# A change to a kernel

A Trainium2 kernel in raw Bass. Each change is traced through the code before it is run; then its result is given, and at the end why.

## The inputs

From the reference program:

~~~python
kernel_name = 'mk_seq_postln_d1_jaxref_r8_310f0e'
~~~

The reference program's inputs, by name, type and shape:

~~~text
L0_attn_x: float32 [16, 512, 128]
L0_attn_Wq: float32 [128, 128]
L0_attn_Wk: float32 [128, 128]
L0_attn_Wv: float32 [128, 128]
L0_attn_Wo: float32 [128, 128]
L0_attn_G1: float32 [128, 8]
L0_attn_G2: float32 [8, 128]
L0_attn_gamma: float32 [128]
L0_attn_beta: float32 [128]
L0_attn_theta: float32 [16, 1, 8]
L0_ffn_router_w: float32 [8, 128]
L0_ffn_rg: float32 [8, 128, 512]
L0_ffn_ru: float32 [8, 128, 512]
L0_ffn_rd: float32 [8, 512, 128]
L0_ffn_sg: float32 [128, 1024]
L0_ffn_su: float32 [128, 1024]
L0_ffn_sd: float32 [1024, 128]
~~~

## The kernel

This version passes the check below. Parts that the changes do not touch are left out, as marked.

~~~python
import concourse.bass as bass
from concourse import mybir
from contextlib import ExitStack
f32 = mybir.dt.float32
f32r = mybir.dt.float32r
bf16 = mybir.dt.bfloat16
i32 = mybir.dt.int32
u32 = mybir.dt.uint32
ALU = mybir.AluOpType
ACT = mybir.ActivationFunctionType
AX = mybir.AxisListType
P = 128
D = 128
B, S = 16, 512
NC = S // P
T = 64
NS = S // T - 1
H, HD = 16, 8
E, FR, FS = 8, 512, 1024
CAP = int(1.25 * B * S / E)
SLOTS = E * CAP
RW = D + 2
NT = B * S
# ... lines 24 to 30 stand in the diff
EPS_RMS = 2.0 ** -23
FAR = 16384.0
TWO_PI = [6.28125, 0.0019350051879882812, 3.01991598e-07]
MAGIC = 12582912.0
PI_IN = 3.1415925
def build(nc, x, wqk, wvg, g1t, g2, wo, gamma, beta, theta, rwt, rg, ru, rd, sg, su, sd, out):
# ... lines 37 to 39 left out
    with ctx:
# ... lines 41 to 46 left out
        x1_d = nc.dram_tensor("x1_rows", [B, P, NC * D], f32, kind="Internal").ap()
        weight_d = nc.dram_tensor("weights", [B, P, 2 * NC], f32, kind="Internal").ap()
        ident = sb("ident", [P, P])
        causal = sb("causal", [P, T])
        before = sb("before", [P, P], bf16)
# ... lines 52 to 81 left out
        QM = sb("QM", [P, 2, 2, 2, 8, P])
# ... lines 83 to 93 left out
        x1 = sb("x1", [P, 2, NC, RW])
# ... lines 95 to 123 left out
        xs = empty[:, 0:2 * S].rearrange("p (i c d) -> p i c d", i=2, c=NC)
# ... lines 125 to 135 left out
        x1t = flat(QM)[:, 48 * P:52 * P].rearrange("p (c d) -> p c d", c=NC)
        y3 = [y2] + [flat(QM)[:, P * i:P * (i + 4)].rearrange("p (c d) -> p c d", c=NC) for i in (56, 60)]
        x1a = flat(QM)[:, 52 * P:56 * P].rearrange("p (c d) -> p c d", c=NC)
# ... lines 139 to 148 left out
        banks = [ctx.enter_context(nc.psum_tensor(f"bank{i}", [P, 512], f32)) for i in range(6)]
        PB, OB, SBK, GB, UB = banks[0:2], banks[2], banks[3], banks[4], banks[5]
        EB = [EB2[:, 0], EB2[:, 1], GB, UB]
# ... lines 152 to 166 left out
        pe_dn = sem("shared_down")
        a_x1h = sem("x1hi_ready"); v_x1l = sem("x1lo_ready"); a_sf = sem("shared_silu"); v_h = sem("shared_hidden"); v_xs = sem("shared_added")
# ... lines 169 to 180 left out
        sp_x1 = sem("sums_stored"); sp_rt = sem("route_stored"); xs_free = sem("sums_kept"); rt_free = sem("route_kept"); sp_woke = sem("sync_woke")
# ... lines 182 to 187 left out
        m_x1 = sem("m_x1_loaded"); m_x1a = sem("m_x1_to_add_loaded"); m_x1T = sem("m_x1_transposed"); m_a = sem("m_x1T_ready")
        m_z = sem("m_sums"); m_s = sem("m_shift"); sp_x1b = sem("x1_stored")
        m_bn = sem("m_stats"); m_ag = sem("m_moments"); m_ve = sem("m_variance_eps"); m_r = sem("m_rstd"); m_o = sem("m_normed")
        m_woke_v = sem("m_vector_woke"); m_woke_g = sem("m_gpsimd_woke")
        def need(eng, s, value):
            if not isinstance(value, int) or value > 0:
                eng.wait_ge(s, value)
        def hold(eng, s, value, woke):
            if not isinstance(value, int) or value > 0:
                eng.wait_ge(s, value)
                eng.sem_inc(woke, 1)
        def last(n):
            return min(n, B - 1) if isinstance(n, int) else n
        def within(b, lo, hi):
            return not isinstance(b, int) or lo <= b <= hi
        def stage1(eng, step):
            for b in (-1, 0, 1, 2):
                step(b, b % 2)
# ... lines 206 to 219 stand in the diff
            with eng.Fori(1, 3) as i:
                for k in (0, 1):
                    step(i * 2 + k, k)
            for e in (6, 7):
# ... lines 224 to 233 stand in the diff
            sp.dma_start(xin[:, 0], x_v[0]).then_inc(ld_x, 16)
            for dst, src in [(sq[:, 0], wqk), (sq[:, 1, 0:D], wvg), (g1t_s, g1t), (g2_s, g2), (wo_s[:], wo),
                             (theta_s[:], theta), (rwt_s[:], rwt),
                             (gam[:], gamma.rearrange("(o d) -> o d", o=1).broadcast_to([P, D])),
                             (bet[:], beta.rearrange("(o d) -> o d", o=1).broadcast_to([P, D]))]:
                sp.dma_start(dst, src).then_inc(ld_w, 16)
# ... lines 240 to 245 left out
            sp.sem_inc(xs_free, 2)
            sp.sem_inc(rt_free, 2)
            fill_r = yd_d.rearrange("(b p j) d -> b p j d", b=B, p=P)
            def step(b, par):
                if within(b, 0, B - 1):
                    sp.dma_start(fill_r[b], zeros[:].unsqueeze(1).broadcast_to([P, 2 * NT // (B * P), D])).then_inc(y_fill, 16)
                if within(b, 0, 13):
                    hold(sp, ld_x, 16 * (b + 2), sp_woke)
# ... lines 254 to 264 stand in the diff
                    hold(sp, sp_x1, 16 * (q + 1), sp_woke)
                    sp.sem_inc(xs_free, 1)
                if within(b, -1, 14):
                    if isinstance(b, int) and b == -1:
                        sp.wait_ge(c_pool, 25)
                    hold(sp, v_qk, 4 * b + 6, sp_woke)
                    for g2 in (0, 1):
                        hold(sp, pe_E, 8 * b + 4 * g2 + 4, sp_woke)
# ... lines 273 to 276 left out
                if within(b, 2, B + 1):
                    hold(sp, v_wts, b - 1, sp_woke)
                    sp.dma_start(weight_d[b - 2], wts[:, par]).then_inc(sp_rt, 16)
                    hold(sp, sp_rt, 16 * (b - 1), sp_woke)
                    sp.sem_inc(rt_free, 1)
            stage1(sp, step)
            sp.wait_ge(pe_av, 4 * B)
# ... lines 284 to 291 left out
            sp.wait_ge(g_sc, P * (B + 1))
# ... lines 293 to 295 left out
            def step(e, par):
                if within(e, 0, E - 2):
                    hold(sp, e_ld, 48 * (e + 1), sp_woke)
                    hold(sp, e_w, 4 * e, sp_woke)
                    hold(sp, e_dn, 3 * e, sp_woke)
                    load_weights(e + 1, 1 - par)
                if within(e, 0, E - 3):
                    hold(sp, e_ldx, 16 * (e + 2), sp_woke)
                    hold(sp, e_xT, 3 * (e + 1), sp_woke)
                    hold(sp, e_goal, e + 1, sp_woke)
                    load_rows(e + 2, par)
# ... lines 307 to 313 stand in the diff
                sp.dma_start(wts3[:, i], weight_d[m]).then_inc(m_ld[i], 16)
            def load_x1(dst, r, s):
                sp.dma_start(dst.rearrange("p c d -> p (c d)"), x1_d[r]).then_inc(s, 16)
            sp.wait_ge(e_goal, E)
            sp.wait_ge(e_xT, 3 * E)
            load_x1(x1t, FIRST_LATE, m_x1)
            load_x1(x1a, FIRST_LATE, m_x1a)
# ... lines 321 to 351 stand in the diff
        @block.gpsimd
        def _(gp):
            g = nc.gpsimd
            g.memset(zeros[:], 0.0).then_inc(c_pool, 1)
            g.memset(empty[:], 0.0).then_inc(c_pool, 1)
# ... lines 357 to 396 left out
            g.iota(x1[:, 0, :, D], [[1, NC]], base=-2 * S, channel_multiplier=NC,
                   allow_small_or_imprecise_dtypes=True).then_inc(c_pool, 1)
            g.iota(x1[:, 1, :, D], [[1, NC]], base=-S, channel_multiplier=NC,
# ... lines 400 to 406 left out
            def step(b, par):
                f = b + 1
                if within(b, 1, B):
                    need(gp, v_ve, 2 * b - 1)
                    g.tensor_tensor(rs[:], ve[:], minus_half[:, 0:NC], ALU.pow).then_inc(g_r1, 1)
                if within(b, 1, B):
# ... lines 413 to 415 left out
                if within(b, -1, 14):
                    need(gp, ld_x, 16 * (f + 1))
                    need(gp, v_ln, 8 * (f - 1))
                    g.tensor_tensor(xb[:, 1 - par], xin[:, 1 - par], bet[:].unsqueeze(1).broadcast_to([P, NC, D]),
                                    ALU.add).then_inc(g_xb, 1)
                if isinstance(b, int) and b == 0:
# ... lines 422 to 426 left out
                if within(b, 2, B + 1):
                    hold(gp, g_sc, P * (b - 1), g_woke)
                    hold(gp, v_slot, b - 1, g_woke)
                    hold(gp, v_e0, b - 1, g_woke)
                    hold(gp, v_tok, b - 1, g_woke)
                    for j in range(2 * NC):
                        g.indirect_dma_start(out=xg_d, out_offset=bass.IndirectOffsetOnAxis(ap=slot[:, par, j:j + 1], axis=0),
                                             in_=x1[:, par, j % NC, :], in_offset=None, bounds_check=SLOTS - 1,
                                             oob_is_err=False).then_inc(g_sc, 16)
            stage1(gp, step)
            gp.wait_ge(pe_vg, 2 * B)
            def split(k, kp):
                for i in (0, 1):
                    hold(gp, e_ld, 48 * (k + 1), m_woke_g)
                    g.tensor_copy(we_hi[:, kp, i], wraw[:, kp, i]).then_inc(e_w, 1)
                    need(gp, e_w, 4 * k + 2 * i + 1)
                    g.tensor_tensor(we_lo[:, kp, i], wraw[:, kp, i], we_hi[:, kp, i].bitcast(f32),
                                    ALU.subtract).then_inc(e_w, 1)
            split(0, 0)
            gp.wait_ge(y_fill, 16 * B)
            def step(e, par):
                if within(e, 0, E - 2):
                    split(e + 1, 1 - par)
                hold(gp, e_goal, e + 1, m_woke_g)
                for n, (t0, cnt) in enumerate(GROUPS):
                    hold(gp, e_y, 3 * e + n + 1, m_woke_g)
# ... lines 453 to 457 left out
            def group(g):
                for j in range(3 if within(g, 0, 4) else 1):
                    m = 3 * g + j
                    need(gp, m_ve, 2 * (m + 1))
                    need(gp, m_o, 4 * (m - 2))
                    nc.gpsimd.tensor_tensor(rs3[:, j], ve[:], minus_half[:, 0:NC], ALU.pow).then_inc(m_r, 1)
                    need(gp, m_r, m + 1)
                    nc.gpsimd.tensor_tensor(shift[:, j], minus_mean[:, j], rs3[:, j], ALU.mult).then_inc(m_s, 1)
            stage3(gp, group)
        @block.scalar
        def _(act):
# ... lines 469 to 482 left out
            def values(f, par, i):
                need(act, pe_vg, 2 * f + i + 1)
                need(act, pe_av, 4 * (f - 1))
                for c in (0, 1):
                    src = PB[i][:, 256 * c:256 * c + D].rearrange("p (j i d) -> p j i d", j=4, i=4)
                    a.activation(vp_view(par, 2 * i + c), src, ACT.Copy).then_inc(a_v, 1)
                need(act, v_y, f - 1)
# ... lines 490 to 497 stand in the diff
                    a.activation(sf[:, f % 2], GB[:], ACT.Silu).then_inc(a_sf, 1)
            def step(b, par):
                f, fp = b + 1, 1 - par
                front, core = within(b, -1, 14), within(b, 0, B - 1)
                if within(b, 1, B):
                    copy_out(b - 1, 3, 1 - par)
                if front:
                    need(act, pe_xT, f + 1)
                    need(act, pe_vg, 2 * f)
                    a.activation(xhi[:, 0], PB[0][:], ACT.Copy).then_inc(a_xhi, 1)
# ... lines 508 to 514 stand in the diff
                    silu(f, fp, 0)
                shared_silu(b, 0)
                if core:
                    copy_out(b, 0, par)
                shared_silu(b, 1)
                if front:
                    silu(f, fp, 1)
                shared_silu(b, 2)
                if core:
                    copy_out(b, 1, par)
                shared_silu(b, 3)
# ... lines 526 to 528 left out
                shared_silu(b, 4)
# ... lines 530 to 532 left out
                shared_silu(b, 5)
                if core:
                    copy_out(b, 2, par)
                shared_silu(b, 6)
                if front:
                    for i in (0, 1):
                        need(act, pe_kt, 2 * f + i + 1)
# ... lines 540 to 549 stand in the diff
            stage1(act, step)
            def step(e, par):
                def split(k, kp):
                    for i, (t0, n) in enumerate(GROUPS):
                        need(act, e_xT, 3 * k + i + 1)
                        if i == 0:
                            need(act, e_gu, 12 * (k - 1))
                        a.activation(xgT_hi[:, kp, P * t0:P * (t0 + n)], PB[(3 * kp + i) % 2][:, 0:P * n],
                                     ACT.Copy).then_inc(e_hi, 1)
                def group(n):
                    for f in range(4):
                        k = 12 * e + 4 * n + f
                        need(act, e_gt, k + 1)
                        need(act, e_h, k - 1)
                        w = P * GROUPS[n][1]
                        a.activation(sq[:, f % 2, 0:w], EB[f % 2][:, 0:w], ACT.Silu).then_inc(e_silu, 1)
# ... lines 566 to 572 left out
                if isinstance(e, int) and e == 0:
                    split(0, 0)
                group(0)
                if within(e, 0, E - 2):
                    split(e + 1, 1 - par)
                group(1)
                rows(0)
                group(2)
# ... lines 581 to 583 left out
            def group(g):
                r = EARLY + g
                def split(r, n):
                    need(act, m_x1T, n)
                    a.activation(x1T[:], PB[1][:], ACT.Copy).then_inc(m_a, 1)
                    need(act, m_a, n)
                    need(act, pe_up, 8 * r)
                    a.activation(xhi[:, 1], x1T[:], ACT.Copy).then_inc(a_x1h, 1)
                def normed(j):
                    m = 3 * g + j
                    need(act, m_s, m + 1)
                    need(act, m_st[j], 16 * g)
                    for c in range(NC):
                        a.activation(xo[:, j, c], y3[j][:, c], ACT.Identity, scale=rs3[:, j, c:c + 1],
                                     bias=shift[:, j, c:c + 1]).then_inc(m_o, 1)
                def shared_silu(f):
                    need(act, pe_gt, 8 * r + f + 1)
                    need(act, v_h, 8 * r + f - 1)
                    a.activation(sf[:, f % 2], (GB[:], EB2[:, 0])[f % 2], ACT.Silu).then_inc(a_sf, 1)
                if isinstance(g, int) and g == 0:
# ... lines 604 to 609 stand in the diff
                    shared_silu(f)
                normed(1)
                for f in (4, 5, 6, 7):
                    shared_silu(f)
                if within(g, 0, 3):
                    split(r + 1, g + 2)
                normed(2)
            stage3(act, group)
        @block.vector
        def _(dve):
# ... lines 620 to 628 left out
            link(v.tensor_reduce(cosine[:], bits[:], AX.X, ALU.add))
# ... lines 630 to 635 left out
            link(v.tensor_scalar(turns, table[:], 0.15915494309189535, phase[:, 0:1], ALU.mult, ALU.add))
            link(v.tensor_scalar(turns, turns, MAGIC, None, ALU.add))
            link(v.tensor_scalar(turns, turns, MAGIC, None, ALU.subtract))
            for part in TWO_PI:
                link(v.scalar_tensor_tensor(table[:], turns, -part, table[:], ALU.mult, ALU.add))
            link(v.tensor_scalar(table[:], table[:], phase[:, 1:2], PI_IN, ALU.add, ALU.min))
# ... lines 642 to 648 left out
            def turn(f, fp, i):
                dst = QT[:, fp, :, i] if i < 2 else KT[:, fp, i % 2]
                need(dve, a_silu, 4 * f + i + 1)
                if i == 0 and isinstance(f, int) and f == 0:
# ... lines 653 to 660 left out
            def mask(b, par, c, i):
                if within(b, 0, B - 1):
                    need(dve, pe_E, 8 * b + 2 * c + i + 1)
                    need(dve, pe_av, 4 * b + c - 1)
                    v.tensor_tensor(EM[:, c % 2, i], EB2[:, i].rearrange("p (h n) -> p h n", h=8),
                                    causal[:].unsqueeze(1).broadcast_to([P, 8, T]), ALU.mult).then_inc(v_mask, 1)
                    k = 2 * c + i
                    if k < NS:
                        need(dve, pe_S, NS * b + k + 1)
# ... lines 670 to 677 stand in the diff
                    need(dve, pe_up, n + 1)
                    if f == 0:
                        need(dve, pe_dn, q)
                    v.tensor_tensor(hs[:, f], sf[:, f % 2], UB[:], ALU.mult).then_inc(v_h, 1)
            def moments(src, dst, n, s_bn, s_ag, woke):
                for c in range(NC):
                    v.bn_stats(st[:, c], src[:, c]).then_inc(s_bn, 1)
                hold(dve, s_bn, 4 * n + 4, woke)
# ... lines 686 to 688 left out
            def step(b, par):
                f, fp = b + 1, 1 - par
                front = within(b, -1, 14)
                back, route = within(b, 1, B), within(b, 2, B + 1)
                R = 9 * (b - 2)
                mask(b, par, 0, 0)
                mask(b, par, 0, 1)
                if front:
# ... lines 697 to 712 stand in the diff
                shared_hidden(b, 1)
                if front:
                    turn(f, fp, 0)
                if back:
                    need(dve, pe_wo, b)
                    need(dve, a_th, 2 * b)
                    v.scalar_tensor_tensor(y2[:].rearrange("p c d -> p (c d)"), th[:, 1 - par], 1.0, PB[0][:], ALU.add,
# ... lines 720 to 722 left out
                    v.tensor_scalar(ve[:], mv[:, :, 1], 4 * EPS, None, ALU.add).then_inc(v_ve, 1)
                mask(b, par, 2, 0)
                shared_hidden(b, 2)
                mask(b, par, 2, 1)
                shared_hidden(b, 3)
# ... lines 728 to 734 left out
                shared_hidden(b, 4)
                if route:
                    hold(dve, v_lg, b - 1, v_woke)
                    for c in range(NC):
                        v.max(m8[:, c], lg[:, c]).then_inc(v_rt, 1)
                    hold(dve, v_rt, R + 4, v_woke)
# ... lines 741 to 750 left out
                    v.tensor_tensor(mb[:], oh[:, 0:NC], oh[:, NC:2 * NC], ALU.add).then_inc(v_M, 1)
                if back:
                    for c in range(NC):
                        v.scalar_tensor_tensor(wv[:, c], y2[:, c], mv[:, c, 0:1], gam[:], ALU.subtract,
                                               ALU.mult).then_inc(v_ln, 1)
                    need(dve, v_ln, 8 * (b - 1) + 4)
                    need(dve, g_xb, b)
                    need(dve, g_r1, b)
# ... lines 759 to 764 stand in the diff
                    need(dve, v_ln, 8 * b)
                    moments(s1, mv2, 2 * (b - 1) + 1, v_bn, v_ag, v_woke)
                    v.tensor_scalar(vq[:, 0], mv2[:, :, 1], EPS, None, ALU.add).then_inc(v_M2, 1)
                    need(dve, v_M2, 3 * (b - 1) + 1)
                    v.reciprocal(vq[:, 1], vq[:, 0]).then_inc(v_M2, 1)
                    need(dve, v_M2, 3 * (b - 1) + 2)
                    v.tensor_tensor(vq[:, 1], vq[:, 1], mv2[:, :, 1], ALU.mult).then_inc(v_M2, 1)
                    need(dve, v_M2, 3 * (b - 1) + 3)
                    v.tensor_scalar(vq[:, 1], vq[:, 1], EPS_RMS, None, ALU.add).then_inc(v_ve, 1)
                mask(b, par, 3, 1)
                shared_hidden(b, 6)
                if route:
# ... lines 777 to 779 left out
                    v.tensor_tensor(slotv[:], posb, eoff[:], ALU.add).then_inc(v_pos, 1)
                    v.tensor_reduce(seen_f[:], mb[:].rearrange("p c e -> p e c"), AX.X, ALU.add).then_inc(v_P, 1)
                    need(dve, v_P, 5 * (b - 2) + 2)
                    need(dve, v_pos, b + 1)
                    v.tensor_tensor(slotv[:], slotv[:], over[:], ALU.add).then_inc(v_P, 1)
                    v.tensor_tensor(seen[:], seen[:], seen_f[:], ALU.add).then_inc(v_M, 1)
                    need(dve, v_P, 5 * (b - 2) + 3)
                    v.tensor_copy(x1[:, par, :, D + 1], ixf[:, 0]).then_inc(v_e0, 1)
# ... lines 788 to 791 left out
                    v.tensor_reduce(slotf[:], pick[:], AX.X, ALU.add).then_inc(v_P, 1)
                    need(dve, v_P, 5 * (b - 2) + 4)
                    need(dve, rt_free, b - 1)
                    v.tensor_scalar(slot[:, par], slotf[:], float(SLOTS), None, ALU.min).then_inc(v_slot, 1)
                    need(dve, a_tw, b - 1)
                    v.tensor_scalar(wts[:, par, 0:NC], tw[:], 0.5, 0.5, ALU.mult, ALU.add).then_inc(v_P, 1)
                    v.tensor_scalar(wts[:, par, NC:2 * NC], tw[:], -0.5, 0.5, ALU.mult, ALU.add).then_inc(v_wts, 1)
                if back:
# ... lines 800 to 811 stand in the diff
                    need(dve, e_ldx, 16 * (k + 1))
                    v.tensor_scalar(second[:], xg[:, kp, :, D + 1], expert[:, 0:1], float(NT), ALU.not_equal,
                                    ALU.mult).then_inc(e_ix, 1)
                    need(dve, e_ix, 3 * k + 1)
                    v.tensor_tensor(goal[:], second[:], xg[:, kp, :, D], ALU.add).then_inc(e_ix, 1)
                    v.tensor_scalar(expert[:], expert[:], 1.0, None, ALU.add).then_inc(e_ix, 1)
# ... lines 818 to 821 left out
                def split(k, kp):
                    for i, (t0, n) in enumerate(GROUPS):
                        need(dve, e_hi, 3 * k + i + 1)
                        if i == 0:
                            need(dve, e_gu, 12 * (k - 1))
                        cols = slice(P * t0, P * (t0 + n))
                        v.tensor_tensor(xgT_lo[:, kp, cols], PB[(3 * kp + i) % 2][:, 0:P * n],
                                        xgT_hi[:, kp, cols].bitcast(f32), ALU.subtract).then_inc(e_lo, 1)
                def group(n):
                    hp = (n + par) % 2
                    for f in range(4):
                        k = 12 * e + 4 * n + f
                        w = P * GROUPS[n][1]
                        need(dve, e_silu, k + 1)
                        need(dve, e_gu, k + 1)
                        if f == 0:
                            need(dve, e_dn, 3 * e + n - 1)
                        v.tensor_tensor(he[:, hp, f, 0:w], sq[:, f % 2, 0:w], EB[2 + f % 2][:, 0:w],
                                        ALU.mult).then_inc(e_h, 1)
                if isinstance(e, int) and e == 0:
                    split(0, 0)
                group(0)
                if within(e, 0, E - 2):
                    split(e + 1, 1 - par)
                group(1)
                group(2)
            stage2(dve, step)
            def group(g):
                r = EARLY + g
                def weighted(j, k):
                    m = 3 * g + j
                    if k == 0:
                        final = isinstance(m, int) and m == B - 1
                        x_in = xs[:, 0] if final else xc[:, j]
                        need(dve, m_ld[j], 64 * (g + 1) - (16 if final else 0))
                        for c in range(NC):
                            v.scalar_tensor_tensor(wv[:, c], ge[:, j, 0, c], wts3[:, j, c:c + 1], x_in[:, c], ALU.mult,
                                                   ALU.add).then_inc(m_z, 1)
                    else:
                        need(dve, m_z, 8 * m + 4)
                        need(dve, m_o, 4 * (m - 2))
                        for c in range(NC):
                            v.scalar_tensor_tensor(y3[j][:, c], ge[:, j, 1, c], wts3[:, j, NC + c:NC + c + 1], wv[:, c],
                                                   ALU.mult, ALU.add).then_inc(m_z, 1)
                def spread(j):
                    m = 3 * g + j
                    need(dve, m_z, 8 * m + 8)
                    moments(y3[j], mv3[:, j], m, m_bn, m_ag, m_woke_v)
                    need(dve, m_r, m)
                    v.tensor_scalar(minus_mean[:, j], mv3[:, j, :, 0], -1.0, None, ALU.mult).then_inc(m_ve, 1)
                    v.tensor_scalar(ve[:], mv3[:, j, :, 1], EPS, None, ALU.add).then_inc(m_ve, 1)
                def hidden(f):
                    n = 8 * r + f
                    need(dve, a_sf, n + 1)
                    need(dve, pe_up, n + 1)
                    if f == 0:
                        need(dve, pe_dn, r)
                    v.tensor_tensor(hs[:, f], sf[:, f % 2], (UB[:], EB2[:, 1])[f % 2], ALU.mult).then_inc(v_h, 1)
                def split(n, r):
                    need(dve, a_x1h, r + 1)
                    v.tensor_tensor(xlo[:, 1], x1T[:], xhi[:, 1].bitcast(f32), ALU.subtract).then_inc(v_x1l, 1)
                def added(r):
                    need(dve, pe_dn, r + 1)
                    need(dve, m_x1a, 16 * g)
                    need(dve, sp_x1, 16 * r)
                    v.tensor_tensor(xs[:, 0], x1a, UB[:].rearrange("p (c d) -> p c d", c=NC), ALU.add).then_inc(v_xs, 1)
                if isinstance(g, int) and g == 5:
                    added(r - 1)
                    need(dve, v_xs, B)
                    weighted(0, 0)
                    weighted(0, 1)
                    spread(0)
# ... lines 894 to 899 stand in the diff
                weighted(1, 0)
                weighted(1, 1)
                if within(g, 1, 4):
                    added(r - 1)
                hidden(0)
                hidden(1)
                spread(1)
                hidden(2)
                hidden(3)
                weighted(2, 0)
                hidden(4)
                weighted(2, 1)
                hidden(5)
                spread(2)
                hidden(6)
                hidden(7)
                if within(g, 0, 3):
                    split(g + 1, r + 1)
            stage3(dve, group)
        @block.tensor
        def _(pe):
# ... lines 921 to 943 left out
            def step(b, par):
                f, fp = b + 1, 1 - par
                front, core = within(b, -1, 14), within(b, 0, B - 1)
                back, route = within(b, 1, B), within(b, 2, B + 1)
                if isinstance(b, int) and b == -1:
# ... lines 949 to 974 left out
                def attend(b, par, c, s):
                    if s == 0:
                        need(pe, a_out, 4 * b + c)
                        need(pe, v_S, NS * b + 2 * c)
                        hold(pe, v_mask, 8 * b + 2 * c + 2, pe_woke)
                    else:
                        need(pe, v_S, NS * b + 2 * c + 1)
                        hold(pe, pe_av0, 4 * b + c + 1, pe_woke)
# ... lines 983 to 987 left out
                            t.matmul(OB[T * half:T * half + T, tok], SM[:, k - 1, T * half:T * half + T],
                                     QT[:, par, c // 2, half, P * (c % 2) + T * s:P * (c % 2) + T * (s + 1)], start=True, stop=False)
                    for i in range(4):
                        for j in range(4):
                            h = 4 * j + i
# ... lines 993 to 1000 stand in the diff
                    ff = slice(P * f, P * (f + 1))
                    if f == 0:
                        need(pe, a_x1h, q + 1)
                        need(pe, v_x1l, q + 1)
                        if isinstance(b, int):
                            need(pe, s_w, 4)
                    need(pe, a_sf, n)
                    three(GB[:], ws_hi[:, 0, ff], ws_lo[:, 0, ff], xhi[:, 1], xlo[:, 1]).then_inc(pe_gt, 1)
                    need(pe, v_h, n)
# ... lines 1010 to 1017 stand in the diff
                    for c in cs:
                        for f in range(8):
                            ins = t.matmul(UB[:, P * c:P * (c + 1)], hs[:, f, P * c:P * (c + 1)], sd_s[:, f],
                                           start=(f == 0), stop=(f == 7))
                    if NC - 1 in cs:
                        ins.then_inc(pe_dn, 1)
# ... lines 1024 to 1031 left out
                shared_down((0, 1))
# ... lines 1033 to 1039 left out
                if route:
                    need(pe, v_x1, 4 * (b - 1))
                    need(pe, a_kt, 2 * last(b) + 2)
                    if isinstance(b, int):
                        need(pe, v_lg, b - 2)
                    for c in range(NC):
                        ins = t.transpose(PB[1][:, P * c:P * (c + 1)], x1[:, par, c, 0:D], ident[:])
                    ins.then_inc(pe_x1T, 1)
                shared_down((2, 3))
# ... lines 1049 to 1051 left out
                shared_pair(0)
                part(1, 1)
                shared_pair(1)
                if front:
                    project(f, 1)
                if back:
                    need(pe, a_out, 4 * b)
                    need(pe, a_silu, 4 * last(b + 1) + 1)
                    if isinstance(b, int):
# ... lines 1061 to 1072 left out
                shared_pair(2)
                part(2, 1)
                shared_pair(3)
# ... lines 1076 to 1078 left out
                shared_pair(4)
# ... lines 1080 to 1087 left out
                shared_pair(5)
                part(3, 1)
                shared_pair(6)
                if front:
                    need(pe, v_qk, 4 * f + 4)
                    for i in (0, 1):
                        need(pe, a_v, 4 * f + 2 * i + 2)
                        need(pe, a_th, 2 * f + i + 1)
                        for c in (0, 1):
                            for half in (0, 1):
# ... lines 1098 to 1103 stand in the diff
                    o = SBK[:, P:P + 8 * NC]
                    t.matmul(o.rearrange("p (c e) -> p c e", c=NC), ones[:], seen[:].unsqueeze(1).broadcast_to([P, NC, 8]),
                             start=True, stop=False)
                    mf = mb[:].rearrange("p c e -> p (c e)")
                    for k in (1, 2, 3):
                        t.matmul(o[:, 8 * k:8 * NC], ones[:], mf[:, 0:8 * (NC - k)], start=False, stop=False,
# ... lines 1110 to 1115 stand in the diff
                return t.matmul(dst, xlo[:, 0, tok], wvg_hi, start=False, stop=True)
            def v_rows(par, c, half, tok):
                v = VP[tok, par, c]
                return bass.AP(tensor=v.tensor, offset=v.offset + 256 * half, ap=[list(v.ap[0]), [128, 2], [40, 4], [1, 8]])
            stage1(pe, step)
            def step(e, par):
# ... lines 1122 to 1150 left out
                if isinstance(e, int) and e == 0:
                    turn_rows(0, 0)
                gate_up(0)
                if within(e, 0, E - 2):
# ... lines 1155 to 1162 left out
            def group(g):
                r = EARLY + g
                def turn_rows(n):
                    need(pe, m_x1, 16 * n)
                    for c in range(NC):
                        ins = t.transpose(PB[1][:, P * c:P * (c + 1)], x1t[:, c], ident[:])
                    ins.then_inc(m_x1T, 1)
                if isinstance(g, int) and g == 0:
                    turn_rows(1)
                if not within(g, 0, 4):
                    return
                need(pe, a_x1h, r + 1)
                need(pe, v_x1l, r + 1)
                for f in range(8):
                    n = 8 * r + f
                    ff = slice(P * f, P * (f + 1))
                    need(pe, a_sf, n - 1)
                    three((GB[:], EB2[:, 0])[f % 2], ws_hi[:, 0, ff], ws_lo[:, 0, ff], xhi[:, 1], xlo[:, 1]).then_inc(pe_gt, 1)
                    need(pe, v_h, n - 1)
                    if f == 0:
                        need(pe, v_xs, r)
                    three((UB[:], EB2[:, 1])[f % 2], ws_hi[:, 1, ff], ws_lo[:, 1, ff], xhi[:, 1], xlo[:, 1]).then_inc(pe_up, 1)
                if within(g, 0, 3):
                    turn_rows(g + 2)
                need(pe, v_h, 8 * (r + 1))
                for c in range(NC):
                    for f in range(8):
                        ins = t.matmul(UB[:, P * c:P * (c + 1)], hs[:, f, P * c:P * (c + 1)], sd_s[:, f],
                                       start=(f == 0), stop=(f == 7))
                ins.then_inc(pe_dn, 1)
            stage3(pe, group)
def kernel(**inputs):
# ... lines 1195 to 1198 left out
    d = {k.split("_", 2)[2]: _np.ascontiguousarray(_np.asarray(v)) for k, v in inputs.items() if k != "L0_attn_x"}
# ... lines 1200 to 1212 left out
    args.append(nc.dram_tensor("out_x", (B, S, D), _mybir.dt.float32, kind="ExternalOutput").ap())
# ... lines 1214 to 1216 left out
~~~

## The check

Each version is built for the chip and then run in the instruction-level simulator with its race detector on. The run must end, and the outputs must be finite and agree with the reference within bounds. A version can fail by a data race, a semaphore race, a deadlock, NaN or inf, wrong values, a read of memory that it has not written, or a refusal by the build. The simulator fills memory that was never written with NaN and refuses most reads of bytes that still belong to an earlier tile.

## Change 1, to the kernel above

~~~diff
--- before.py
+++ after.py
@@ -24,7 +24,7 @@
 NOWHERE = 4.0 * NT
 CT = CAP // P
 LATE = 5
-FIRST_LATE = B - 2 - LATE
+FIRST_LATE = B - 1 - LATE
 EARLY = B - LATE
 GROUPS = [(0, 4), (4, 4), (8, 2)]
 EPS = 1e-5
@@ -206,14 +206,11 @@
             with eng.Fori(1, 5) as i:
                 for k in (1, 2):
                     step(i * 2 + k, k % 2)
-            for b in range(11, B + 3):
+            for b in range(11, B + 2):
                 step(b, b % 2)
         def shared_turn(b):
-            if not isinstance(b, int):
+            if not isinstance(b, int) or 2 <= b < FIRST_LATE + 2:
                 return b - 2
-            if 2 <= b < FIRST_LATE + 2:
-                return b - 2
-            return b - 2 - LATE if B <= b <= B + 1 else None
         def stage2(eng, step):
             for e in (0, 1):
                 step(e, e)
@@ -224,10 +221,10 @@
                 step(e, e % 2)
         def stage3(eng, group):
             group(0)
-            with eng.Fori(1, 4) as g:
+            with eng.Fori(1, 3) as g:
                 group(g)
-            group(4)
-            group(5)
+            for g in (3, 4, 5):
+                group(g)
         block = ctx.enter_context(nc.Block())
         @block.sync
         def _(sp):
@@ -254,11 +251,13 @@
                     hold(sp, pe_xT, b + 1, sp_woke)
                     hold(sp, g_xb, b + 1, sp_woke)
                     sp.dma_start(xin[:, par], x_v[b + 2]).then_inc(ld_x, 16)
-                if isinstance(b, int) and FIRST_LATE + 2 <= b < FIRST_LATE + 2 + LATE:
+                if isinstance(b, int) and (FIRST_LATE + 2 <= b < B or b == B + 1):
                     hold(sp, v_x1, 4 * (b - 1), sp_woke)
                     sp.dma_start(x1_d[b - 2].rearrange("p (c d) -> p c d", c=NC), x1[:, par, :, 0:D]).then_inc(sp_x1b, 16)
-                    hold(sp, sp_x1b, 16 * (b - 2 - FIRST_LATE + 1), sp_woke)
+                    hold(sp, sp_x1b, 16 * min(b - 2 - FIRST_LATE + 1, LATE), sp_woke)
                 q = shared_turn(b - 1)
+                if isinstance(b, int) and b == B + 1:
+                    q = EARLY - 1
                 if q is not None:
                     hold(sp, v_xs, q + 1, sp_woke)
                     sp.dma_start(x1_d[b - 3], xs[:, 1 - par].rearrange("p c d -> p (c d)")).then_inc(sp_x1, 16)
@@ -307,7 +306,7 @@
             stage2(sp, step)
             ge_r = yd_d.rearrange("(m p c) d -> m p (c d)", p=P, c=NC)
             def load_batch(m, i):
-                if not isinstance(m, int) or m != FIRST_LATE + LATE - 1:
+                if not isinstance(m, int) or m != B - 1:
                     sp.dma_start(xc[:, i].rearrange("p c d -> p (c d)"), x1_d[m]).then_inc(m_ld[i], 16)
                 for k in (0, 1):
                     sp.dma_start(ge[:, i, k].rearrange("p c d -> p (c d)"), ge_r[m + k * B]).then_inc(m_ld[i], 16)
@@ -321,31 +320,33 @@
             sp.wait_ge(e_sc[0], 16 * CT * E // 2)
             sp.wait_ge(e_sc[1], 16 * CT * E // 2)
             load_batch(B - 2, 0)
-            load_batch(B - 1, 1)
+            load_batch(0, 1)
             def group(g):
-                q, r = EARLY + g, FIRST_LATE + g
+                q = EARLY + g
+                def late(i):
+                    return B - 1 if isinstance(i, int) and i == LATE - 1 else FIRST_LATE + i
                 for j in range(3 if within(g, 0, 4) else 2):
                     n = 3 * g + j
                     if within(n, 1, B):
                         hold(sp, m_o, 4 * n, sp_woke)
-                        m = n - 3 if not isinstance(n, int) or n > 2 else n - 3 + B
+                        m = n - 2 if not isinstance(n, int) or 1 < n < B else {1: B - 2, B: B - 1}[n]
                         sp.dma_start(out_v[m], xo[:, (j + 2) % 3]).then_inc(m_st[(j + 2) % 3], 16)
                     def load_next():
                         if within(n, 0, B - 3):
                             hold(sp, m_z, 8 * n, sp_woke)
-                            load_batch(n, (j + 2) % 3)
+                            load_batch(n + 1 if not isinstance(n, int) or n < B - 3 else B - 1, (j + 2) % 3)
                     if not isinstance(g, int) or g < 4 or j > 0:
                         load_next()
                     if j == 0 and within(g, 1, 4):
                         hold(sp, v_xs, q, sp_woke)
-                        sp.dma_start(x1_d[r - 1], xs[:, 0].rearrange("p c d -> p (c d)")).then_inc(sp_x1, 16)
-                        load_x1(x1a, r, m_x1a)
+                        sp.dma_start(x1_d[late(g - 1)], xs[:, 0].rearrange("p c d -> p (c d)")).then_inc(sp_x1, 16)
+                        load_x1(x1a, late(g), m_x1a)
                         hold(sp, sp_x1, 16 * q, sp_woke)
                     if isinstance(g, int) and g == 4 and j == 0:
                         load_next()
-                    if j == 1 and within(g, 0, 3):
+                    if j == 1 and within(g, 0, LATE - 2):
                         hold(sp, m_x1T, g + 1, sp_woke)
-                        load_x1(x1t, r + 1, m_x1)
+                        load_x1(x1t, late(g + 1), m_x1)
             stage3(sp, group)
             for i, n in enumerate((6, 5, 5)):
                 sp.wait_ge(m_st[i], 16 * n)
@@ -490,8 +491,8 @@
                 src = PB[i][:].rearrange("p (c n) -> p c n", c=2)[:, :, D:2 * D]
                 dst = th[:, par].rearrange("p (c n) -> p c n", c=NC)[:, 2 * i:2 * i + 2]
                 a.activation(dst, src, ACT.Tanh, scale=0.5).then_inc(a_th, 1)
-            def shared_silu(b, f):
-                q = shared_turn(b)
+            def shared_silu(b, f, q=None):
+                q = shared_turn(b) if q is None else q
                 if q is not None:
                     need(act, pe_gt, 8 * q + f + 1)
                     need(act, v_h, 8 * q + f - 1)
@@ -508,7 +509,7 @@
                 if within(b, 2, B + 1):
                     need(act, pe_x1T, b - 1)
                     a.activation(x1T[:], PB[1][:], ACT.Copy).then_inc(a_x1T, 1)
-                if shared_turn(b) is not None:
+                if shared_turn(b) is not None or isinstance(b, int) and b == B:
                     need(act, a_x1T, b - 1)
                     a.activation(xhi[:, 1], x1T[:], ACT.Copy).then_inc(a_x1h, 1)
                 if front:
@@ -540,10 +541,16 @@
                         need(act, pe_S, NS * (f - 1))
                         a.activation(Kt[:, fp, 2 * i:2 * i + 2], PB[i][:].rearrange("p (c n) -> p c n", c=2),
                                      ACT.Copy).then_inc(a_kt, 1)
+                if isinstance(b, int) and b == B + 1:
+                    shared_silu(b, 4, EARLY - 1)
+                    shared_silu(b, 5, EARLY - 1)
                 if within(b, 2, B + 1):
                     need(act, v_gap, b - 1)
                     a.activation(tw[:], gapr[:], ACT.Tanh, scale=0.5).then_inc(a_tw, 1)
                 shared_silu(b, 7)
+                if isinstance(b, int) and b >= B:
+                    for f in ((0, 1, 2, 3), (6, 7))[b - B]:
+                        shared_silu(b, f, EARLY - 1)
             def vp_view(par, c):
                 v = VP[:, par, c]
                 return bass.AP(tensor=v.tensor, offset=v.offset, ap=[list(v.ap[0]), [128, 4], [40, 4], [1, 8]])
@@ -604,6 +611,13 @@
                     split(r, 1)
                 if isinstance(g, int) and g == 5:
                     normed(0)
+                    return
+                if isinstance(g, int) and g == 0:
+                    for f in range(8):
+                        shared_silu(f)
+                    split(r + 1, 2)
+                    for j in range(3):
+                        normed(j)
                     return
                 normed(0)
                 for f in (0, 1, 2, 3):
@@ -670,8 +684,14 @@
                         need(dve, pe_av, 4 * (b - 1) + (k + 1) // 2 + 1)
                         v.tensor_tensor(SM[:, k], SBK[:, 0:128], headmask[:].rearrange("p t n -> p (t n)"),
                                         ALU.mult).then_inc(v_S, 1)
-            def shared_hidden(b, f):
-                q = shared_turn(b)
+            def shared_add(par, q):
+                if q is not None:
+                    need(dve, pe_dn, q + 1)
+                    need(dve, xs_free, q + 1)
+                    v.tensor_tensor(xs[:, 1 - par], x1[:, 1 - par, :, 0:D],
+                                    UB[:].rearrange("p (c d) -> p c d", c=NC), ALU.add).then_inc(v_xs, 1)
+            def shared_hidden(b, f, q=None):
+                q = shared_turn(b) if q is None else q
                 if q is not None:
                     n = 8 * q + f
                     need(dve, a_sf, n + 1)
@@ -697,16 +717,11 @@
                     need(dve, a_xhi, f + 1)
                     need(dve, pe_vg, 2 * f)
                     v.tensor_tensor(xlo[:, 0], PB[0][:], xhi[:, 0].bitcast(f32), ALU.subtract).then_inc(v_xlo, 1)
-                q = shared_turn(b)
+                q = shared_turn(b) if not isinstance(b, int) or b != B else EARLY - 1
                 if q is not None:
                     need(dve, a_x1h, q + 1)
                     v.tensor_tensor(xlo[:, 1], x1T[:], xhi[:, 1].bitcast(f32), ALU.subtract).then_inc(v_x1l, 1)
-                q = shared_turn(b - 1)
-                if q is not None:
-                    need(dve, pe_dn, q + 1)
-                    need(dve, xs_free, q + 2 if isinstance(b, int) and b == B + 1 else q + 1)
-                    v.tensor_tensor(xs[:, 1 - par], x1[:, 1 - par, :, 0:D], UB[:].rearrange("p (c d) -> p c d", c=NC),
-                                    ALU.add).then_inc(v_xs, 1)
+                shared_add(par, shared_turn(b - 1))
                 mask(b, par, 1, 0)
                 shared_hidden(b, 0)
                 mask(b, par, 1, 1)
@@ -759,6 +774,9 @@
                     for c in range(NC):
                         v.scalar_tensor_tensor(s1[:, c], wv[:, c], rs[:, c:c + 1], xb[:, 1 - par, c], ALU.mult,
                                                ALU.add).then_inc(v_ln, 1)
+                if isinstance(b, int) and b == B + 1:
+                    shared_hidden(b, 4, EARLY - 1)
+                    shared_hidden(b, 5, EARLY - 1)
                 mask(b, par, 3, 0)
                 shared_hidden(b, 5)
                 if back:
@@ -800,12 +818,17 @@
                     need(dve, g_r2, b)
                     need(dve, g_sc, P * (b - 1))
                     if isinstance(b, int):
-                        need(dve, sp_x1b, 16 * (min(b - 3, FIRST_LATE + LATE - 1) - FIRST_LATE + 1))
+                        need(dve, sp_x1b, 16 * min(b - 2 - FIRST_LATE, LATE - 1))
                     for c in range(NC):
                         v.tensor_scalar(x1[:, 1 - par, c, 0:D], s1[:, c], mv2[:, c, 0:1], rr[:, 1 - par, 0, c:c + 1],
                                         ALU.subtract, ALU.mult).then_inc(v_x1, 1)
                     v.tensor_scalar(x1[:, 1 - par, :, D], x1[:, 1 - par, :, D], 2.0 * S, None, ALU.add).then_inc(v_tok, 1)
                 shared_hidden(b, 7)
+                if isinstance(b, int) and b >= B:
+                    for f in ((0, 1, 2, 3), (6, 7))[b - B]:
+                        shared_hidden(b, f, EARLY - 1)
+                    if b == B + 1:
+                        shared_add(par, EARLY - 1)
             stage1(dve, step)
             def step(e, par):
                 def goals(k, kp):
@@ -894,6 +917,19 @@
                     return
                 if isinstance(g, int) and g == 0:
                     split(0, r)
+                    for f in range(6):
+                        hidden(f)
+                    weighted(0, 0)
+                    hidden(6)
+                    weighted(0, 1)
+                    hidden(7)
+                    split(1, r + 1)
+                    spread(0)
+                    for j in (1, 2):
+                        weighted(j, 0)
+                        weighted(j, 1)
+                        spread(j)
+                    return
                 weighted(0, 0)
                 weighted(0, 1)
                 spread(0)
@@ -993,8 +1029,8 @@
                             ins = t.matmul(OB[32 * j:32 * j + 32, tok], VP[keys, par, c, 32 * h:32 * h + 32],
                                            EM[keys, c % 2, h // 8, h % 8], start=(k == 0 and i == 0), stop=(i == 3))
                     ins.then_inc((pe_av0, pe_av)[s], 1)
-                def shared_pair(f):
-                    q = shared_turn(b)
+                def shared_pair(f, q=None):
+                    q = shared_turn(b) if q is None else q
                     if q is None:
                         return
                     n = 8 * q + f
@@ -1010,8 +1046,8 @@
                     if f == 0:
                         need(pe, v_xs, q)
                     three(UB[:], ws_hi[:, 1, ff], ws_lo[:, 1, ff], xhi[:, 1], xlo[:, 1]).then_inc(pe_up, 1)
-                def shared_down(cs):
-                    q = shared_turn(b - 1)
+                def shared_down(cs, q=None):
+                    q = shared_turn(b - 1) if q is None else q
                     if q is None:
                         return
                     need(pe, v_h, 8 * (q + 1))
@@ -1098,6 +1134,9 @@
                                 ins = t.transpose(PB[i][:, 256 * c + P * half:256 * c + P * half + P],
                                                   KT[:, fp, half, P * (2 * i + c):P * (2 * i + c + 1)], ident[:])
                         ins.then_inc(pe_kt, 1)
+                if isinstance(b, int) and b == B + 1:
+                    shared_pair(4, EARLY - 1)
+                    shared_pair(5, EARLY - 1)
                 if route:
                     need(pe, v_M, 6 * (b - 2) + 3)
                     need(pe, v_S, NS * (last(b) + 1))
@@ -1110,6 +1149,11 @@
                                  skip_group_check=True)
                     t.matmul(o, before[:], mf, start=False, stop=True).then_inc(pe_pos, 1)
                 shared_pair(7)
+                if isinstance(b, int) and b >= B:
+                    for f in ((0, 1, 2, 3), (6, 7))[b - B]:
+                        shared_pair(f, EARLY - 1)
+                    if b == B + 1:
+                        shared_down(range(NC), EARLY - 1)
             def three_r(dst, tok):
                 t.matmul(dst, xhi[:, 0, tok], wvg_hi, start=True, stop=False)
                 t.matmul(dst, xhi[:, 0, tok], wvg_lo, start=False, stop=False)
~~~

### Trace

1. The hunks, in order.
 - Constants: FIRST_LATE goes from 9 to 10; LATE=5 and EARLY=11 stay.
 - `stage1` ends at step 17 instead of 18. `shared_turn` gives a count only for steps 2..11. `stage3` loops over groups 1, 2 and unrolls 3, 4, 5.
 - SP stage 1: which x1 rows are stored raw (`sp_x1b`), and the sum store of q=10 at step 17.
 - SP stage 3: batch order of `load_batch` and output stores, `late(i)`, x1t and x1a loads (`m_x1`, `m_x1a`, `m_o`, `m_z`).
 - ACT: an explicit q for `shared_silu`, xhi written at step 16, extra silus at steps 16 and 17, and a new group 0 body in stage 3.
 - DVE: `shared_add`, extra hiddens, the `sp_x1b` wait, and a new group 0 body.
 - PE: extra `shared_pair` and `shared_down` calls on banks GB and UB.

2. Do the batches still add up? Steps 2..11 give q=0..9, batches 0..9. Step 16 prepares q=10 from x1T of batch b-2=14. Raw stores happen for b=12..15 (batches 10..13) and b=17 (batch 15). The `sp_x1b` holds are 16, 32, 48, 64, and then min(6,5)*16=80. Five increments of 16 match.

3. Is x1 overwritten before a raw row is out? DVE at step b writes slot 1-par over batch b-3, waiting for `16 * min(b - 2 - FIRST_LATE, LATE - 1)`. That is 16 at b=13 (batch 10) and 64 at b=16 (batch 13). At b=12 it is 0 and skipped, but batch 9 was read by `shared_add` on DVE earlier in that step. This closes.

4. Can the tail of stage 1 stick? At step 16, PE pair 0 needs `a_x1h` 11, `v_x1l` 11, `a_sf` 80, `v_h` 80 and `v_xs` 10. ACT writes xhi for b==B, count 11; DVE follows with `v_x1l` 11; q=9 supplied the 80s and q=9's add at step 12 gives `v_xs` 10.
 Pairs 1..3 alternate with silu and hidden on both sides, at the end of each engine's step. At step 17, x1T is rewritten after `pe_x1T` 16, which PE issues after its wait on `v_x1l` 11, so DVE's read of x1T is over.
 Pairs 4 and 5 precede the position matmul on PE; ACT places silus 4 and 5 before its `v_gap` wait, and DVE places hiddens 4 and 5 before its late route block. Pairs 6 and 7 come last everywhere. `shared_down(range(NC), ...)` contains c=3, so `pe_dn` reaches 11. The printed lines show no cycle here.

5. Is xs free for q=10? `xs_free` starts at 2 and stands at 11 after q=8's store; `need(dve, xs_free, q + 1)` asks for 11. The slot is xs[:, 0] at par=1, the one SP stores to x1_d[14]. SP blocks on `v_xs` 11 at step 17, while DVE there needs `rt_free` 16, already reached after step 15. This closes.

6. Stage 3 batch order: slot positions run 14, 0, 1, ..., 13, 15. Output at n writes position n-1: n=1 gives 14, n=2 gives 0, n=15 gives 13, n=16 gives 15. In the register loop n is 3..8, giving n-2. Batch 13's sum is stored in group 4, j=0, before the postponed `load_next()`. Batch 15 loads no x, and the wait is 64*6-16=368, equal to 5*64+48. The order is consistent.

7. Group 0 of stage 3, engine by engine. ACT now runs:
 - `split(r, 1)`, eight `shared_silu(f)`
 - `split(r + 1, 2)`
 - `for j in range(3): normed(j)`
 `split(r + 1, 2)` starts with `need(act, m_x1T, 2)`. Who makes `m_x1T` reach 2? PE's `turn_rows(1)` gives 1. The second is `turn_rows(g + 2)`, n=2 at g=0, which first waits `need(pe, m_x1, 16 * n)`, so 32.

8. Who makes `m_x1` reach 32? Before group 0, `load_x1(x1t, FIRST_LATE, m_x1)` gives 16. The next increment is `load_x1(x1t, late(g + 1), m_x1)` in SP's group, under `if j == 1 and within(g, 0, LATE - 2)`, so g=0, j=1.
 SP's run of group 0:
 - j=0, n=0: no output, since `within(n, 1, B)` is false; `load_next()` holds on m_z 0, which `hold` skips, and loads batch 1 into slot 2.
 - j=1, n=1: first `hold(sp, m_o, 4 * n, sp_woke)`, so `m_o` >= 4; then the store, `load_next()`, then the hold on `m_x1T` 1 and the x1t load.
 The load therefore sits behind `m_o` 4 on SP's own stream, after a blocking wait.

9. Can `m_o` reach 4 without the split? `m_o` is incremented only in `normed`, four per call. In group 0 the first `normed` stands after `split(r + 1, 2)` in ACT's program. The Trainium skill's page on the PSUM buffer gives ScalarE a strict FIFO queue, so no later activation can pass the wait. The ring is: ACT waits `m_x1T` 2, PE waits `m_x1` 32, SP waits `m_o` 4, ACT owes `m_o`.

10. Does another line break the ring? `hold` only adds a sem_inc after its wait. The old body called `normed(0)` before the silus and `normed(1)` before the split, which let SP pass n=1; the new body loses that. DVE joins the jam too: `split(1, r + 1)` waits `a_x1h` 13 from ACT's stuck split, and `spread(0)`, which leads to the statistics that `normed(0)` needs, comes after it. No wait in the ring depends on timing.

11. Weighing: stage 1's tail, the row stores and the batch order close on their counts. The cycle in group 0 is fixed by program order on ACT, PE, SP and DVE, so it is certain on every schedule and no wrong value can reach the end before it. The forecast is a deadlock at the second x1 transpose of stage 3.

Verdict before the run: it deadlocks (chance of passing: 3 in 100).

### Result

The version deadlocked.

~~~text
DeadlockException: Deadlock detected!
simulate(): machine quiescent with 52 timeline(s) still parked — deadlock:
  core 0 I-10915: parked on SemWait { wait: SyncWait { sync_type: semaphore, id: 197, ant_name: Some("m_x1_loaded"), wait_mode: sem_ge_imm, wait_value: Some(32), wait_reg: None }, receive_overhead_ns: 29 }
  core 0 I-1749: parked on SemWait { wait: SyncWait { sync_type: semaphore, id: 206, ant_name: Some("m_variance_eps"), wait_mode: sem_ge_imm, wait_value: Some(2), wait_reg: None }, receive_overhead_ns: 35 }
[cut]
~~~

## Trying a fix

Steps 7 to 10 found it: `m_x1_loaded` 32 is PE's wait in `turn_rows(2)`, and `m_variance_eps` 2 is Pool's first wait, starved behind DVE's `split(1, r + 1)`. The second x1t load must precede SP's `m_o` 4; moving ACT's split alone would leave DVE's stuck.

~~~diff
--- before.py
+++ after.py
@@ -345,5 +345,5 @@
                     if isinstance(g, int) and g == 4 and j == 0:
                         load_next()
-                    if j == 1 and within(g, 0, LATE - 2):
+                    if j == (0 if isinstance(g, int) and g == 0 else 1) and within(g, 0, LATE - 2):
                         hold(sp, m_x1T, g + 1, sp_woke)
                         load_x1(x1t, late(g + 1), m_x1)
~~~

In group 0 the load now waits only for `m_x1T` 1, which PE gives before its first pair, so `m_x1` reaches 32 without any `normed`. The old rows of x1t are read by then, and batch 11 was stored under a held `sp_x1b` in stage 1. Later groups and all counts stay. The remaining risk is a fault in stage 3 that the stop hid; groups 1 to 5 close on their printed counts. Chance of passing: 90 in 100.

The patched version passed the check.

The run confirms that the moved load ends the ring, in the simulator; the patched version was not run on a chip. The patch cures the fault. It keeps the new group bodies and gives up only that SP's n=1 store and the batch load after it now follow a wait for `m_x1T` 1. Putting `normed(0)` and `spread(0)` ahead of both second splits is another place to mend, so it is not the case that the load must precede SP's `m_o` 4. "Pool's first wait" is its first wait in stage 3.

## Why change 1 failed

Each engine takes its waits in program order, so a cycle of waits across their streams deadlocks on every schedule; the waits of this ring are read from the code. Before the change DVE's `spread(0)` also stood ahead of its second split, so the statistics for `normed(0)` came in time. A chip would very likely hang too (not run); the Trainium skill's page on hangs names unsatisfiable semaphore waits as a cause.

The trace in hindsight. The forecast was right, by the true cause. Steps 7 to 10 decided it, and they hold. Step 4 rested partly on left-out lines in the stage 1 tail. The failing run got as far as the stage 3 waits, and the patched version, which differs from the failing one only in the moved load, settles the doubts of steps 2 to 6 for the simulator.

To carry over. When one engine's stage body is reordered so that a wait comes before the calls that raise a semaphore, follow what satisfies that wait back through every engine and check that none of it is queued behind a wait for an increment that those calls still owe.
